# A change to a kernel

A Trainium2 kernel in raw Bass. Each change is traced through the code before it is run; then its result is given, and at the end why.

## The inputs

The reference program's inputs, by name, type and shape:

~~~text
x: float32 [4, 256, 256]
ctx_512: float32 [4, 256, 64]
g_xattn: float32 [1]
g_ffn: float32 [1]
L0_xattn_W0: float32 [8, 64, 32]
L0_xattn_a_self0: float32 [8, 32]
L0_xattn_a_neigh0: float32 [8, 32]
L0_xattn_b0: float32 [8, 32]
L0_xattn_W1: float32 [8, 256, 32]
L0_xattn_a_self1: float32 [8, 32]
L0_xattn_a_neigh1: float32 [8, 32]
L0_xattn_b1: float32 [8, 32]
L0_ffn_router_w: float32 [16, 256]
L0_ffn_router_bias: float32 [16]
L0_ffn_Wu: float32 [16, 256, 128]
L0_ffn_Wg: float32 [16, 256, 128]
L0_ffn_Wd: float32 [16, 128, 256]
L0_ffn_Su: float32 [1, 256, 256]
L0_ffn_Sg: float32 [1, 256, 256]
L0_ffn_Sd: float32 [1, 256, 256]
~~~

## The kernel

This version passes the check below. Parts that the changes do not touch are left out, as marked.

~~~python
from contextlib import ExitStack
import concourse.bass as bass
from concourse import mybir
F32 = mybir.dt.float32
F32R = mybir.dt.float32r
U32 = mybir.dt.uint32
I32 = mybir.dt.int32
ALU = mybir.AluOpType
ACT = mybir.ActivationFunctionType
AX = mybir.AxisListType
P = 128
HEADS, F_OUT = 8, 32
# ... lines 13 to 16 left out
EXPERTS, SHARED = 16, 2
STEPS = EXPERTS + SHARED
PAIRS = HEADS // 2
TOP = 2
X_SLOTS, Y_SLOTS, R_SLOTS = 7, 4, 8
LOT = 3
RAW_SLOTS = 6
UNITS = ((0, 0), (1, 0), (2, 0), (3, 0), (0, 1), (1, 1), (2, 1), (3, 1))
# ... lines 25 to 30 stand in the diff
    T = N // P
    C = D // P
    HF = HEADS * F_OUT
    HO = F_OUT + 1
    F_IN = ctx_t.shape[1]
    LAYERS = 2
    NU = len(UNITS)
    TOKENS = B * N
# ... lines 39 to 47 left out
    with ExitStack() as ctx:
        def sb(name, shape, dt=F32):
            return ctx.enter_context(nc.sbuf_tensor(name, shape, dt))
        def psum(name, shape):
            return ctx.enter_context(nc.psum_tensor(name, shape, F32))
        def sem(name):
            return ctx.enter_context(nc.semaphore(name))
        ident = sb("ident", [P, P])
        pick = sb("pick", [P, 3, HEADS])
        earlier = sb("earlier", [P, P], F32R)
# ... lines 58 to 81 left out
        gate = sb("gate", [P, 2])
# ... lines 83 to 90 left out
        down_w = sb("down_w", [P, STEPS, D])
        x_res = sb("x_res", [P, B, T, D])
# ... lines 93 to 108 left out
        rows_e = sb("rows_e", [P, N])
        rows_h = sb("rows_h", [P, N], F32R)
        rows_r = sb("rows_r", [P, 2, N], F32R)
        rows_t = sb("rows_t", [P, N])
        rows_q = sb("rows_q", [P, N])
        t_nat = sb("t_nat", [P, 2, C, 3, HEADS])
# ... lines 115 to 122 stand in the diff
        h1_t = sb("h1_t", [P, 2, C, N])
        n_var = sb("n_var", [P, B, T])
        n_rstd = sb("n_rstd", [P, B, T])
        n_shift = sb("n_shift", [P, B, T])
        x_hat = sb("x_hat", [P, 2, TOP, T, RW])
        x_hi = sb("x_hi", [P, B, C, N], F32R)
        x_lo = sb("x_lo", [P, B, C, N], F32R)
# ... lines 130 to 145 left out
        pos = sb("pos", [P, B, TOP, T], U32)
# ... lines 147 to 152 left out
        past = sb("past", [P, EXPERTS])
        n_past = sb("n_past", [P, 1])
# ... lines 155 to 160 stand in the diff
        th, hid_out = a_all[:, 0:2], a_all[:, 2:4]
        hid = w_prod
        x_in = mask_t[:].rearrange("p a c n -> p (a c n)")[:, 0:X_SLOTS * RW].rearrange("p (s w) -> p s w", w=RW)
# ... lines 164 to 170 stand in the diff
        ps_rows = psum("ps_rows", [P, 2, N])
        ps_feat = psum("ps_feat", [P, C, HF])
# ... lines 173 to 178 stand in the diff
        ps_xt = [ps_nat[:, 0, 0:N].rearrange("p (c q) -> p c q", c=C), ps_nat[:, 1, 0:N].rearrange("p (c q) -> p c q", c=C)]
        ps_ht = [ps_rows[:, 0, 0:P], ps_feat[:, 0, 0:P]]
        ps_y = [ps_pv[:, 0, :], ps_pv[:, 2, :]]
        x_landed = [sem(f"x{a}_landed") for a in range(B)]
        ctx_landed = [sem(f"ctx{a}_landed") for a in range(B)]
        gates_landed = sem("gates_landed")
# ... lines 185 to 191 stand in the diff
        gat_ready, masks_ready = sem("gat_ready"), sem("masks_ready")
        router_const, zeros_ready, zeroed = sem("router_const"), sem("zeros_ready"), sem("zeroed")
        up_hi_ready, up_ready = sem("up_hi_ready"), sem("up_ready")
        dve_step, pool_step = sem("dve_step"), sem("pool_step")
        m_var_ready, x_max_ready, m_scale_ready = sem("m_var_ready"), sem("x_max_ready"), sem("m_scale_ready")
        mask_ready, mask_turned, mask_t_ready = sem("mask_ready"), sem("mask_turned"), sem("mask_t_ready")
        xg_ready = sem("xg_ready")
        rows_ready, feat_ps, row_max_ready, row_terms = (sem("rows_ready"), sem("feat_ps"),
                                                         sem("row_max_ready"), sem("row_terms"))
        rows_exp, rows_r_ready, rows_t_ready = sem("rows_exp"), sem("rows_r_ready"), sem("rows_t_ready")
# ... lines 202 to 213 stand in the diff
        logits_ready, rexp_in, rexp_out = sem("logits_ready"), sem("rexp_in"), sem("rexp_out")
        rows_named, weighed_ready = sem("rows_named"), sem("weighed_ready")
        hot_ready, ranks_ready, pos_ready = sem("hot_ready"), sem("ranks_ready"), sem("pos_ready")
        scattered = [sem(f"scattered{a}") for a in range(B)]
# ... lines 218 to 222 left out
        y_sent = [sem(f"y_sent{i}") for i in range(Y_SLOTS)]
# ... lines 224 to 227 left out
        y_landed = [sem(f"y_landed{g}") for g in range(B)]
# ... lines 229 to 235 left out
        def graph_after(k, layer):
            a, i = unit(k)
            return a if i == layer else None
        def weights_of(k):
            n = {0: 0, 1: 1, 4: 2, 5: 3, 6: 4, 7: 5}.get(k)
            return range(LOT * n, LOT * n + LOT) if n is not None else ()
        @block.sync
        def _(sp):
            def load_graph(a):
                sp.dma_start(x_res[:, a], x_view[a]).then_inc(x_landed[a], 16)
                sp.dma_start(xc_t[0:F_IN, a, :], ctx_t[a]).then_inc(ctx_landed[a], 16)
            load_graph(0)
            sp.dma_start(w_raw[0][0:F_IN], w0.rearrange("(c p) n -> p c n", p=F_IN)).then_inc(gat_landed[0], 16)
            sp.dma_start(a_bc[0][0], a_self[0].partition_broadcast(P)).then_inc(gat_landed[0], 16)
            sp.dma_start(a_bc[0][1], a_neigh[0].partition_broadcast(P)).then_inc(gat_landed[0], 16)
            sp.dma_start(w_raw[0][F_IN:F_IN + 1, 0, :], b0.partition_broadcast(1)).then_inc(gat_landed[0], 16)
            load_graph(1)
            sp.dma_start(gate_raw[:], gates.partition_broadcast(P)).then_inc(gates_landed, 16)
            load_graph(2)
            sp.dma_start(w_raw[1][:], w1.rearrange("(c p) n -> p c n", p=P)).then_inc(gat_landed[1], 16)
            sp.dma_start(a_bc[1][0], a_self[1].partition_broadcast(P)).then_inc(gat_landed[1], 16)
            sp.dma_start(a_bc[1][1], a_neigh[1].partition_broadcast(P)).then_inc(gat_landed[1], 16)
            sp.dma_start(b1_bc[:], b1.partition_broadcast(P)).then_inc(gat_landed[1], 16)
            load_graph(3)
            sp.dma_start(rt_raw[:], router_t.rearrange("(c p) e -> p c e", p=P)).then_inc(router_landed, 16)
            sp.dma_start(rbias[:], router_bias.partition_broadcast(P)).then_inc(router_landed, 16)
# ... lines 262 to 267 left out
            def load_up(n):
                first = n * LOT
                if first >= RAW_SLOTS:
                    sp.wait_ge(up_ready, first - RAW_SLOTS + LOT)
                for k, (routed, shared) in enumerate(((wu, su), (wg, sg))):
                    slot = first % RAW_SLOTS
                    r = max(0, min(LOT, EXPERTS - first))
                    sp.dma_start(up_raw[:, slot:slot + r, k, :], routed[:, first:first + r, :]
                                 ).then_inc(up_landed[n], 16)
                    if r < LOT:
                        sp.dma_start(up_raw[:, slot + r:slot + LOT, k, :], shared).then_inc(up_landed[n], 16)
            for n in range(RAW_SLOTS // LOT):
                load_up(n)
            sp.wait_ge(zeros_ready, 1)
            for i in range(clears):
# ... lines 283 to 290 stand in the diff
                if j % 8 == 0:
# ... lines 292 to 294 left out
                if j == 0:
                    for a in range(B):
                        sp.wait_ge(scattered[a], 16 * TOP * T)
                if j >= X_SLOTS:
                    sp.wait_ge(y_row_ready, j - X_SLOTS + 1)
                    sp.wait_ge(y_ready, j - X_SLOTS + 1)
# ... lines 301 to 304 left out
            for i in range(Y_SLOTS):
                sp.wait_ge(y_sent[i], 16 * len(range(i, TILES, Y_SLOTS)))
            for g in range(0, B, 2):
                sp.dma_start(y_got[g].rearrange("p k f -> p (k f)"), y_view[g]).then_inc(y_landed[g], 16)
            for g in range(B):
                sp.wait_ge(rows_out, g + 1)
                sp.dma_start(out_view[g], x_res[:, g]).then_inc(out_stored, 16)
            sp.wait_ge(out_stored, 16 * B)
        @block.gpsimd
        def _(pool):
            steps = [0]
            def link(ins):
                ins.then_inc(pool_step, 1)
                steps[0] += 1
                pool.wait_ge(pool_step, steps[0])
            pool.memset(ident[:], 0.0).then_inc(pool_const, 1)
# ... lines 321 to 347 left out
            def rows_split(k):
                pool.wait_ge(rows_exp, k + 1)
                if k >= 2:
                    pool.wait_ge(edge_ready, PAIRS * (k - 1))
                pool.tensor_tensor(rows_r[:, k % 2], rows_e[:], rows_h[:].bitcast(F32), ALU.subtract
                                   ).then_inc(rows_r_ready, 1)
            def scale_features(k):
                i = UNITS[k][1]
                pool.wait_ge(raw_ready, k + 1)
                raw = feat_raw[:].rearrange("p c (h o) -> p c h o", h=HEADS)
                if i == 1:
                    pool.wait_ge(gat_landed[1], 64)
                    link(pool.tensor_tensor(feat_raw[:], feat_raw[:],
# ... lines 361 to 371 stand in the diff
                for t in range(T):
                    last = pool.tensor_scalar(n_shift[:, a, t:t + 1], meanvar[:, t, 0:1], n_rstd[:, a, t:t + 1],
                                              -1.0, ALU.mult, ALU.mult)
                last.then_inc(n_rstd_ready, 1)
            def name_rows(a):
# ... lines 377 to 383 stand in the diff
                pool.wait_ge(up_hi_ready, e + 1)
# ... lines 385 to 411 left out
            def send(j):
                pool.wait_ge(y_row_ready, j + 1)
                pool.wait_ge(y_ready, j + 1)
                pool.indirect_dma_start(
                    y_tok[:], bass.IndirectOffsetOnAxis(y_row[:, j % R_SLOTS:j % R_SLOTS + 1], 0),
                    y_sb[:, j % Y_SLOTS, :], None).then_inc(y_sent[j % Y_SLOTS], 16)
# ... lines 418 to 423 left out
                name_rows(a)
# ... lines 425 to 430 stand in the diff
                    mask_scale(k + 2)
                for e in weights_of(k):
                    if k == NU - 1 and e == STEPS - 1:
                        scatter(0)
                    low_part(e)
                if k + 1 < NU:
# ... lines 437 to 448 left out
        def _(act):
            def row_exps(k):
# ... lines 451 to 454 left out
                act.activation(r_bias[:], s, ACT.Identity, bias=t_room[:, 0:1], scale=-1.0).then_inc(row_terms, 1)
                act.activation(t_over[:], t, ACT.Relu, bias=s, scale=1.0 - SLOPE).then_inc(row_terms, 1)
                act.activation(own[:], s, ACT.Copy, scale=of_s[:, 0:1]).then_inc(row_terms, 1)
# ... lines 458 to 460 left out
                act.activation(rows_e[:], ps_rows[:, 0], ACT.Exp, bias=r_bias[:, 0:1]).then_inc(row_terms, 1)
                act.wait_ge(row_terms, 5 * k + 2)
# ... lines 463 to 468 stand in the diff
                act.wait_ge(t_bias_ready, k + 1)
                act.activation(rows_t[:], ps_rows[:, 1], ACT.Relu, bias=t_bias[:, 0:1], scale=t_scale[:, 0:1]
# ... lines 471 to 474 left out
                act.activation(rows_q[:], rows_t[:], ACT.Exp, bias=t_room[:, 0:1], scale=-1.0
                               ).then_inc(rows_q_ready, 1)
            def evict_features(k):
                act.wait_ge(feat_ps, k + 1)
                if k:
                    act.wait_ge(feat_ready, k)
                act.activation(feat_raw[:], ps_feat[:], ACT.Copy).then_inc(raw_ready, 1)
            def evict_t(k):
                act.wait_ge(t_ps, k + 1)
                if k >= 2:
                    act.wait_ge(p_done, HEADS * (k - 1))
# ... lines 486 to 513 stand in the diff
                    act.wait_ge(mask_turned, a)
                for t in range(T):
                    last = act.activation(mask[:, t], x_less[:, t], ACT.Exp, scale=m_scale[:, a, t:t + 1])
                last.then_inc(mask_ready, 1)
            def take_gate(a):
                act.wait_ge(m_scale_ready, a + 1)
                act.activation(x_res[:, a].rearrange("p t d -> p (t d)"), x_res[:, a].rearrange("p t d -> p (t d)"),
                               ACT.Identity, bias=less_gate[:, 0:1]).then_inc(xg_ready, 1)
            def high_part(e):
                act.wait_ge(up_landed[e // LOT], 32 if (e // LOT + 1) * LOT <= EXPERTS else 64)
                act.activation(up_hi[:, e].rearrange("p k f -> p (k f)"),
                               up_raw[:, e % RAW_SLOTS].rearrange("p k f -> p (k f)"), ACT.Copy
                               ).then_inc(up_hi_ready, 1)
# ... lines 527 to 530 left out
            def high(a):
                act.wait_ge(xhat_turned, a + 1)
                if a == 0:
                    act.wait_ge(zeroed, 16 * clears)
                act.activation(x_hi[:, a].rearrange("p c n -> p (c n)"), ps_mix, ACT.Copy
                               ).then_inc(hi_ready, 1)
            def hat(a):
                act.wait_ge(n_rstd_ready, a + 1)
# ... lines 539 to 545 stand in the diff
                last.then_inc(xhat_ready, 1)
            def copy_hat(a):
                act.wait_ge(xhat_ready, a + 1)
                act.activation(rows_of[a][:, 1, :, 0:D], rows_of[a][:, 0, :, 0:D], ACT.Copy
                               ).then_inc(xhat_copied, 1)
# ... lines 551 to 590 stand in the diff
                    act.wait_ge(ug_read, s - 1)
                act.activation(th[:, s % 2], ps_edge[s % 2][:, 0, :], ACT.Tanh, scale=0.5).then_inc(tanh_done, 1)
            def tile_high(j):
# ... lines 594 to 596 left out
                act.activation(xt_hi[:, j % 2], ps_xt[j % 2], ACT.Copy).then_inc(hi_done, 1)
            def tile_tanh(j):
# ... lines 599 to 601 left out
                act.activation(th_r[:, j % 2], ps_edge[j % 2][:, 0, 0:P], ACT.Tanh, scale=0.5).then_inc(th_done, 1)
            def tile_ht(j):
# ... lines 604 to 606 left out
                act.activation(ht_r[:, j % 2], ps_ht[j % 2], ACT.Copy).then_inc(hto_done, 1)
            def tile_y(j):
                act.wait_ge(y_done, j + 1)
                if j >= Y_SLOTS:
                    act.wait_ge(y_sent[j % Y_SLOTS], 16 * (j // Y_SLOTS))
                act.activation(y_sb[:, j % Y_SLOTS], ps_y[j % 2], ACT.Copy,
                               scale=x_in[:, j % X_SLOTS, D + 1:D + 2]).then_inc(y_ready, 1)
            act.wait_ge(gates_landed, 16)
            act.activation(gate[:], gate_raw[:], ACT.Tanh).then_inc(gate_ready, 1)
# ... lines 616 to 627 stand in the diff
            hat(3)
            route_exp(2)
            high(3)
            copy_hat(3)
            route_exp(3)
# ... lines 633 to 646 left out
            for i in range(Y_SLOTS):
                act.wait_ge(y_sent[i], 16 * len(range(i, TILES, Y_SLOTS)))
# ... lines 649 to 653 left out
        def _(dve):
# ... lines 655 to 660 left out
            def link(ins):
                mark(ins)
                settle()
# ... lines 664 to 680 left out
            def gat_weights(i, sides=(0, 1)):
                K, c = w_raw[i].shape[0], w_raw[i].shape[1]
                if i == 0:
                    K = F_IN
# ... lines 685 to 688 left out
                for side in sides:
# ... lines 690 to 694 left out
                    for cc in range(c):
                        to = w_rows[i][0:K, cc, side, :].rearrange("p (g q) -> p g q", g=GROUPS)[:, :, 0:8]
# ... lines 697 to 704 left out
            def moments(src, of_var, ready):
# ... lines 706 to 711 left out
                dve.tensor_scalar(of_var, meanvar[:, :, 1], EPS, None, ALU.add).then_inc(ready, 1)
            def mask_stats(a):
                dve.wait_ge(x_landed[a], 16)
                dve.tensor_reduce(x_max[:, a], x_res[:, a], AX.X, ALU.max).then_inc(x_max_ready, 1)
                moments(x_res[:, a], m_var[:, a], m_var_ready)
# ... lines 717 to 720 left out
                dve.tensor_reduce(row_max[:], ps_rows[:], AX.X, ALU.max).then_inc(row_max_ready, 1)
# ... lines 722 to 729 stand in the diff
                n = HEADS * k + h
                dve.wait_ge(edge_ready, n // 2 + 1)
# ... lines 732 to 762 stand in the diff
                    dve.wait_ge(n_rstd_ready, a)
                moments(x_res[:, a], n_var[:, a], n_var_ready)
            def low(a):
                dve.wait_ge(hi_ready, a + 1)
                dve.tensor_tensor(x_lo[:, a].rearrange("p c n -> p (c n)"), ps_mix,
# ... lines 768 to 789 left out
            def hot(a):
# ... lines 791 to 798 left out
                link(dve.tensor_tensor(both_hot[:], onehot[:, a, 0], onehot[:, a, 1], ALU.add))
                link(dve.tensor_tensor(seen[:, a + 1], seen[:, a].bitcast(F32), both_hot[:, 0].bitcast(F32), ALU.add))
                dve.tensor_tensor(seen[:, a + 1], seen[:, a + 1].bitcast(F32), both_hot[:, 1].bitcast(F32), ALU.add
                                  ).then_inc(hot_ready, 1)
            def weigh(a):
                dve.wait_ge(rexp_out, a + 1)
# ... lines 805 to 811 stand in the diff
                link(dve.tensor_tensor(r_sum[:], r_top[:, 0], r_top[:, 1], ALU.add))
                link(dve.reciprocal(r_inv[:], r_sum[:]))
                dve.scalar_tensor_tensor(rows_of[a][:, :, :, D + 1], r_top[:], 0.5,
                                         r_inv[:].unsqueeze(1).to_broadcast([P, TOP, T]), ALU.mult, ALU.mult
                                         ).then_inc(weighed_ready, 1)
            def positions(a):
                dve.wait_ge(ranks_ready, a + 1)
                ranks = ps_rank[:, 0:T * EXPERTS].rearrange("p (t e) -> p t e", t=T)
                link(dve.tensor_tensor(place[:], ranks, first_row[:].unsqueeze(1).to_broadcast([P, T, EXPERTS]),
# ... lines 821 to 849 left out
            def task(k, h):
                before, after = k - 1, k + 1
                done, gone, routed = (graph_after(k - n, 1) for n in (1, 2, 3))
                if h == 0 and 0 <= after < NU:
                    row_maxima(after)
                if h == 0 and routed is not None:
                    top_two_in(routed)
                if h == 1 and routed is not None:
                    top_two(routed)
                    hot(routed)
                if h == 2 and routed is not None:
                    weigh(routed)
                if h == 3 and routed is not None:
                    positions(routed)
                if k == 0 and h in (3, 5):
                    gat_weights(1, (h // 2 - 1,))
                if k == 0 and h == 7:
# ... lines 867 to 880 stand in the diff
                u, gt = ps_edge[s % 2][:, 0, :], ps_edge[s % 2][:, 1, :]
                dve.wait_ge(tanh_done, s + 1)
                dve.scalar_tensor_tensor(hid[:, s % 2], th[:, s % 2], 1.0, u, ALU.add, ALU.mult).then_inc(q_done, 1)
# ... lines 884 to 886 left out
                dve.scalar_tensor_tensor(hid_out[:, s % 2], hid[:, s % 2], 0.5, gt, ALU.mult, ALU.mult
# ... lines 888 to 900 left out
            def result_rows(j):
                if j >= R_SLOTS:
                    dve.wait_ge(y_sent[j % Y_SLOTS], 16 * ((j - R_SLOTS) // Y_SLOTS + 1))
                dve.tensor_tensor(y_row[:, j % R_SLOTS:j % R_SLOTS + 1], x_in[:, j % X_SLOTS, D:D + 1],
                                  spare[:, j % Y_SLOTS:j % Y_SLOTS + 1], ALU.max).then_inc(y_row_ready, 1)
            def tile_hid(j):
# ... lines 907 to 913 left out
                dve.tensor_tensor(h_r[:, j % 2], hid_r[:, j % 2], gt, ALU.mult).then_inc(h_done, 1)
            def bring(g, k):
# ... lines 916 to 920 left out
                last = dve.scalar_tensor_tensor(x_res[:, g], y_got[g][:, k].rearrange("p (t d) -> p t d", t=T),
                                                gate[:, 1:2], x_res[:, g], ALU.mult, ALU.add)
                if k == 0:
                    mark(last)
# ... lines 925 to 931 stand in the diff
            mask_stats(1)
# ... lines 933 to 935 left out
            for k in range(NU):
                for h in range(HEADS):
                    edge(k, h)
                    task(k, h)
# ... lines 940 to 950 stand in the diff
            top_two_in(2)
# ... lines 952 to 985 left out
        def _(pe):
            nat_free = [None, None, None]
            def take(bank, sem_of_reader, value):
                if nat_free[bank] is not None:
                    pe.wait_ge(*nat_free[bank])
                nat_free[bank] = (sem_of_reader, value)
            def four_turns(src, done):
                for t in range(T):
                    for c in range(C):
                        last = pe.transpose(ps_mix[:, c * N + t * P:c * N + (t + 1) * P],
                                            src[:, t, c * P:(c + 1) * P], ident[:])
                last.then_inc(done, 1)
            def turn_mask(a):
                pe.wait_ge(mask_ready, a + 1)
                take(0, mask_t_ready, a + 1)
                four_turns(mask, mask_turned)
            def rows(k):
# ... lines 1003 to 1006 left out
                else:
                    pe.wait_ge(h1_ready, a + 1)
# ... lines 1009 to 1017 left out
            def features(k):
                a, i = UNITS[k]
                take(2, raw_ready, k + 1)
                for t in range(T):
# ... lines 1022 to 1024 left out
                    else:
                        for c in range(C):
                            last = pe.matmul(ps_feat[:, t], h1_t[:, a % 2, c, t * P:(t + 1) * P], w_raw[1][:, c, :],
                                             start=(c == 0), stop=(c == C - 1))
# ... lines 1029 to 1035 stand in the diff
                                     pick[:].rearrange("p j h -> p (j h)"), start=True, stop=True)
                last.then_inc(t_ps, 1)
            def edges(k, j):
                n = PAIRS * k + j
                if j == 0:
                    pe.wait_ge(rows_r_ready, k + 1)
                if n >= 2:
                    pe.wait_ge(p_done, 2 * (n - 1))
                for h in range(2 * j, 2 * j + 2):
# ... lines 1045 to 1078 stand in the diff
                four_turns(rows_of[a][:, 0], xhat_turned)
            def route(a):
# ... lines 1081 to 1083 left out
                take(2, rexp_in, a + 1)
                for t in range(T):
                    parts = [(x_hi, rt_hi), (x_lo, rt_hi), (x_hi, rt_lo)]
                    todo = [(c, l, r) for c in range(C) for l, r in parts]
# ... lines 1088 to 1091 left out
            def ranks(a):
# ... lines 1093 to 1095 left out
                else:
                    pe.wait_ge(rows_q_ready, NU)
# ... lines 1098 to 1102 left out
                if a == B - 1:
                    last = pe.matmul(ps_rank[:, T * EXPERTS:(T + 1) * EXPERTS], ones[:], seen[:, B], start=True,
                                     stop=True)
                last.then_inc(ranks_ready, 1)
            def turn_table():
                pe.wait_ge(table_ready, 1)
                take(2, table_i_ready, 1)
                for k in range(2):
                    last = pe.matmul(ps_route[0:1, k * P:(k + 1) * P], table[:, k:k + 1], ident[:], start=True, stop=True)
                last.then_inc(table_turned, 1)
# ... lines 1113 to 1135 stand in the diff
                    pe.wait_ge(h_done, TILES)
                if s >= 2:
                    pe.wait_ge(ug_read, s - 1)
                for k in range(2):
                    parts = [(up_hi, x_hi), (up_hi, x_lo), (up_lo, x_hi)]
                    todo = [(c, w, m) for c in range(C) for w, m in parts]
                    for j, (c, w, m) in enumerate(todo):
                        last = pe.matmul(ps_edge[s % 2][:, k, :], w[:, e, k, c * P:(c + 1) * P],
# ... lines 1144 to 1168 left out
            def tile_up(j, e):
# ... lines 1170 to 1174 left out
                to = ps_edge[j % 2][:, 0, :].rearrange("p (k f) -> p k f", k=2)
# ... lines 1176 to 1179 left out
            def turn_h(j):
# ... lines 1181 to 1183 left out
                pe.transpose(ps_ht[j % 2], h_r[:, j % 2], ident[:]).then_inc(ht_done, 1)
# ... lines 1185 to 1195 left out
            spread_t(0)
            turn_mask(0)
# ... lines 1198 to 1200 left out
            for k in range(NU):
# ... lines 1202 to 1214 stand in the diff
            route(2)
            turn_hat(3)
# ... lines 1217 to 1226 left out
            _, experts = nc.values_load_multi_w_load_instructions(
                table_i[0:1, 0, 0:TILES], engines=[mybir.EngineType.PE], min_val=0, max_val=EXPERTS - 1,
# ... lines 1229 to 1234 stand in the diff
                    turn_tile(j + 1)
# ... lines 1236 to 1289 left out
~~~

## The check

Each version is built for the chip and then run in the instruction-level simulator with its race detector on. The run must end, and the outputs must be finite and agree with the reference within bounds. A version can fail by a data race, a semaphore race, a deadlock, NaN or inf, wrong values, a read of memory that it has not written, or a refusal by the build. The simulator fills memory that was never written with NaN and refuses most reads of bytes that still belong to an earlier tile.

## Change 1, to the kernel above

~~~diff
--- before.py
+++ after.py
@@ -25,6 +25,9 @@
 MASK_SLOT = {-1: 0, 0: 1, 1: 2, 2: 3}
 SLOT = {u: k for k, u in enumerate(UNITS)}
 GROUPS = 4
+QUAD = 4
+GATE_SLOT = {2: (0,), 3: (1, 2), 4: (3,)}
+LATE_DOWN = (8, 16)
 def flamingo_block(nc, x, ctx_t, gates, w0, w1, a_self, a_neigh, b0, b1, router_t, router_bias,
                    wu, wg, su, sg, wd, sd, out):
     B, N, D = x.shape
@@ -115,8 +118,8 @@
         feat_raw = sb("feat_raw", [P, C, HF])
         feat = sb("feat", [P, 2, C, HEADS, HO])
         prob = sb("prob", [P, 4, C, N])
-        pv_t = sb("pv_t", [P, PAIRS, N])
-        inv_sum = sb("inv_sum", [P, T, HEADS])
+        y_sb = sb("y_sb", [P, Y_SLOTS, N])
+        f_sum, w_inv = y_sb[:, 0:2], y_sb[:, 2:4]
         z = sb("z", [P, T, HF])
         earlier_f = z[:, 0, 0:P]
         att = sb("att", [P, T, HF])
@@ -155,6 +158,7 @@
         off_row = sb("off_row", [P, 1])
         table = sb("table", [P, 2])
         table_i = sb("table_i", [1, 2, TILES + 1], I32)
+        terms = [prob[:], down_w[:, LATE_DOWN[0]:LATE_DOWN[1], :].rearrange("p (a c) n -> p a c n", c=C)]
         last_hat = prob[:].rearrange("p a c n -> p (a c n)")[:, 0:TOP * T * RW].rearrange(
             "p (k t w) -> p k t w", k=TOP, t=T)
         rows_of = [x_hat[:, 0], x_hat[:, 1], x_hat[:, 0], last_hat]
@@ -164,7 +168,6 @@
         xt_hi, xt_lo = (sel_row[:, 4 * i:4 * i + 4, :].rearrange("p (b c) q -> p b c q", b=2) for i in range(2))
         th_r, hid_r = (mask[:, i, :].rearrange("p (b q) -> p b q", b=2) for i in range(2))
         h_r, ht_r = (x_less[:, i, :].rearrange("p (b q) -> p b q", b=2) for i in range(2))
-        y_sb = pv_t
         y_got = [t[:].rearrange("p a c n -> p (a c n)").rearrange("p (g k f) -> p g k f", g=2, k=TOP)[:, i]
                  for t in (prob, mask_t) for i in range(2)]
         ps_edge = [psum(f"ps_edge{i}", [P, 2, N]) for i in range(2)]
@@ -173,6 +176,7 @@
         ps_pv = psum("ps_pv", [P, PAIRS, N])
         ps_nat = psum("ps_nat", [P, T, 512])
         ps_mix = ps_nat[:, 0, :]
+        ps_sum, ps_weight = ps_pv[:, 0:2], ps_pv[:, 2:4]
         ps_route = ps_feat[:].rearrange("p c f -> p (c f)")
         ps_rank = ps_rows[:].rearrange("p c f -> p (c f)")
         ps_acc = [ps_pv[:, T * i:T * (i + 1)] for i in range(2)]
@@ -185,7 +189,7 @@
         gat_landed = [sem(f"gat{i}_landed") for i in range(LAYERS)]
         router_landed = sem("router_landed")
         up_landed = [sem(f"up_landed{i}") for i in range(STEPS // LOT)]
-        down_landed = sem("down_landed")
+        down_landed, late_down_landed = sem("down_landed"), sem("late_down_landed")
         out_stored = sem("out_stored")
         pool_const, const_ready = sem("pool_const"), sem("const_ready")
         gate_ready, rt_ready = sem("gate_ready"), sem("rt_ready")
@@ -202,12 +206,11 @@
         rows_q_ready, t_ps, t_nat_ready = sem("rows_q_ready"), sem("t_ps"), sem("t_nat_ready")
         t_bias_ready = sem("t_bias_ready")
         raw_ready, weight_ready, feat_ready = sem("raw_ready"), sem("weight_ready"), sem("feat_ready")
-        pv_zeroed, edge_ready, p_done, pv_done = (sem("pv_zeroed"), sem("edge_ready"), sem("p_done"),
-                                                  sem("pv_done"))
-        pv_out, pv_turned = [sem(f"pv_out{i}") for i in range(2)], sem("pv_turned")
-        elu_exp = sem("elu_exp")
-        z_done, elu_act, elu_sum, z_turned, h1_ready = (sem("z_done"), sem("elu_act"), sem("elu_sum"),
-                                                        sem("z_turned"), sem("h1_ready"))
+        edge_ready, p_done, sums_done, quad_done = (sem("edge_ready"), sem("p_done"), sem("sums_done"),
+                                                    sem("quad_done"))
+        f_sum_out, inv_ready = sem("f_sum_out"), sem("inv_ready")
+        z_done, elu_step, elu_act, h1_ready, att_turned = (sem("z_done"), sem("elu_step"), sem("elu_act"),
+                                                           sem("h1_ready"), sem("att_turned"))
         x2_ready, n_var_ready, n_rstd_ready = sem("x2_ready"), sem("n_var_ready"), sem("n_rstd_ready")
         xhat_ready, xhat_turned, xhat_copied = sem("xhat_ready"), sem("xhat_turned"), sem("xhat_copied")
         hi_ready, lo_ready = sem("hi_ready"), sem("lo_ready")
@@ -283,8 +286,11 @@
                 clear(i)
             for n in range(RAW_SLOTS // LOT, STEPS // LOT):
                 load_up(n)
-            sp.dma_start(down_w[:, 0:EXPERTS, :], wd).then_inc(down_landed, 16)
             sp.dma_start(down_w[:, EXPERTS:STEPS, :], sd).then_inc(down_landed, 16)
+            sp.dma_start(down_w[:, 0:LATE_DOWN[0], :], wd[:, 0:LATE_DOWN[0], :]).then_inc(down_landed, 16)
+            sp.wait_ge(quad_done, 2 * NU)
+            sp.dma_start(down_w[:, LATE_DOWN[0]:LATE_DOWN[1], :], wd[:, LATE_DOWN[0]:LATE_DOWN[1], :]
+                         ).then_inc(late_down_landed, 16)
             sp.wait_ge(table_i_ready, 1)
             x_of = [None]
             def load_tile(j):
@@ -361,11 +367,19 @@
                                             b1_bc[:].unsqueeze(1).to_broadcast([P, C, HF]), ALU.add))
                 pool.wait_ge(weight_ready, k + 1)
                 if k >= 2:
-                    pool.wait_ge(pv_done, PAIRS * (k - 1))
+                    pool.wait_ge(quad_done, 2 * (k - 1))
                 weight = feat[:, k % 2, :, :, F_OUT:HO]
                 pool.tensor_tensor(feat[:, k % 2, :, :, 0:F_OUT], raw,
                                    weight.to_broadcast([P, C, HEADS, F_OUT]), ALU.mult
                                    ).then_inc(feat_ready, 1)
+            def weigh_sums(k):
+                pool.wait_ge(inv_ready, k + 1)
+                pool.wait_ge(f_sum_out, k + 1)
+                if k and UNITS[k - 1][1] == 0:
+                    pool.wait_ge(h1_ready, k)
+                elif k:
+                    pool.wait_ge(att_turned, k - SLOT[(0, 1)])
+                pool.tensor_tensor(z[:], f_sum, w_inv, ALU.mult).then_inc(z_done, 1)
             def norm_rstd(a):
                 pool.wait_ge(n_var_ready, a + 1)
                 link(pool.tensor_tensor(n_rstd[:, a], n_var[:, a], minus_half[:], ALU.pow))
@@ -377,7 +391,7 @@
                 if a == 2:
                     pool.wait_ge(scattered[0], 16 * TOP * T)
                 if a == B - 1:
-                    pool.wait_ge(pv_done, PAIRS * NU)
+                    pool.wait_ge(quad_done, 2 * NU)
                 pool.iota(rows_of[a][:, :, :, D], pattern=[[T, TOP], [1, T]], base=Y_SLOTS * P + a * TOP * N,
                           channel_multiplier=TOP * T, allow_small_or_imprecise_dtypes=True).then_inc(rows_named, 1)
             def low_part(e):
@@ -425,6 +439,8 @@
             for k in range(NU):
                 if graph_after(k - 2, 1) is not None:
                     norm_rstd(graph_after(k - 2, 1))
+                if k:
+                    weigh_sums(k - 1)
                 if k + 1 < NU:
                     rows_split(k + 1)
                 if k + 2 < B:
@@ -463,6 +479,7 @@
                 act.activation(top[:], t, ACT.Identity, bias=t_over[:, 0:1], scale=SLOPE).then_inc(row_terms, 1)
                 act.wait_ge(row_terms, 5 * k + 4)
                 act.activation(rows_h[:], rows_e[:], ACT.Copy, scale=kind[:, 1:2]).then_inc(rows_exp, 1)
+            def row_scales(k):
                 act.wait_ge(row_terms, 5 * k + 5)
                 act.activation(t_bias[:], top[:], ACT.Identity, bias=own[:, 0:1], scale=of_top[:, 0:1]
                                ).then_inc(t_bias_ready, 1)
@@ -486,28 +503,25 @@
                     act.wait_ge(weight_ready, k - 1)
                 act.activation(t_nat[:, k % 2].rearrange("p c j h -> p (c j h)"),
                                ps_nat[:, 1, 0:C * 3 * HEADS], ACT.Copy).then_inc(t_nat_ready, 1)
-            def evict_pv(k, half):
-                act.wait_ge(pv_done, PAIRS * k + 2 * half + 2)
+            def evict_sums(k):
+                act.wait_ge(sums_done, 2 * k + 2)
                 if k:
-                    act.wait_ge(pv_turned, k)
-                act.activation(pv_t[:, 2 * half:2 * half + 2], ps_pv[:, 2 * half:2 * half + 2], ACT.Copy
-                               ).then_inc(pv_out[half], 1)
-            def elu(k):
-                act.wait_ge(z_done, k + 1)
-                turned = sum(1 for b, l in UNITS[:k] if l == 0)
-                if turned:
-                    act.wait_ge(z_turned, turned)
-                if k - turned:
-                    act.wait_ge(x2_ready, k - turned)
-                act.activation(att[:], z[:], ACT.Exp).then_inc(elu_exp, 1)
-                act.wait_ge(elu_exp, k + 1)
-                act.activation(z[:], z[:], ACT.Relu).then_inc(elu_act, 1)
-            def evict_h1(a):
-                act.wait_ge(z_turned, a + 1)
-                if a >= 2:
-                    act.wait_ge(feat_ps, SLOT[(a - 2, 1)] + 1)
-                act.activation(h1_t[:, a % 2].rearrange("p c n -> p (c n)"), ps_mix, ACT.Copy, bias=-1.0
-                               ).then_inc(h1_ready, 1)
+                    act.wait_ge(z_done, k)
+                act.activation(f_sum, ps_sum, ACT.Copy).then_inc(f_sum_out, 1)
+            elu_steps = [0]
+            def elu(k, halves=slice(0, 2)):
+                act.wait_ge(z_done, k + (halves.stop if k == NU - 1 else 1))
+                if k and UNITS[k - 1][1] == 0:
+                    act.wait_ge(h1_ready, k)
+                elif k:
+                    act.wait_ge(att_turned, k - SLOT[(0, 1)])
+                act.activation(att[:, halves], z[:, halves], ACT.Relu, scale=-1.0).then_inc(elu_step, 1)
+                elu_steps[0] += 1
+                act.wait_ge(elu_step, elu_steps[0])
+                last = act.activation(att[:, halves], att[:, halves], ACT.Exp, scale=-1.0)
+                if UNITS[k][1] == 1:
+                    last = act.activation(z[:, halves], z[:, halves], ACT.Relu)
+                last.then_inc(elu_act, 1)
             def mask_exp(a):
                 act.wait_ge(m_scale_ready, a + 1)
                 if a:
@@ -539,7 +553,7 @@
                 if a == 2:
                     act.wait_ge(scattered[0], 16 * TOP * T)
                 if a == B - 1:
-                    act.wait_ge(pv_done, PAIRS * NU)
+                    act.wait_ge(quad_done, 2 * NU)
                 for t in range(T):
                     last = act.activation(rows_of[a][:, 0, t, 0:D], x_res[:, a, t], ACT.Identity,
                                           bias=n_shift[:, a, t:t + 1], scale=n_rstd[:, a, t:t + 1])
@@ -551,40 +565,46 @@
             def route_exp(a):
                 act.wait_ge(rexp_in, a + 1)
                 act.activation(r_exp[:], r_exp[:], ACT.Exp).then_inc(rexp_out, 1)
-            def task(k, h):
+            def slot(k):
                 before, after = k - 1, k + 1
                 gone, routed = graph_after(k - 2, 1), graph_after(k - 3, 1)
-                if h == 0 and graph_after(k - 2, 0) is not None:
-                    evict_h1(graph_after(k - 2, 0))
-                if h == 1 and 0 <= before < NU:
-                    evict_pv(before, 1)
-                if h == 1 and 0 <= after < NU:
+                highs = list(weights_of(k))
+                if 0 <= before:
+                    evict_sums(before)
+                if after < NU:
                     row_exps(after)
-                if h == 2 and k in MASK_SLOT:
+                if routed is not None:
+                    route_exp(routed)
+                if gone is not None:
+                    hat(gone)
+                if after < NU:
+                    row_scales(after)
+                if 0 <= before:
+                    elu(before)
+                if 0 <= k and after < NU:
+                    evict_features(after)
+                if highs:
+                    high_part(highs[0])
+                if k in MASK_SLOT:
                     mask_exp(MASK_SLOT[k])
-                    take_gate(MASK_SLOT[k])
-                if h == 2 and routed is not None:
-                    route_exp(routed)
-                if h == 2 and gone is not None:
-                    hat(gone)
-                if h == 5 and gone is not None and after == NU:
+                if gone is not None and after == NU:
                     high(gone)
-                if h == 5 and 0 <= before < NU:
-                    elu(before)
-                if h == 5 and 0 <= after < NU:
+                if after < NU:
                     evict_t(after)
-                if h == 5 and k in MASK_SLOT:
+                if gone is not None and after < NU:
+                    high(gone)
+                if gone is not None:
+                    copy_hat(gone)
+                if highs:
+                    high_part(highs[1])
+                if k in MASK_SLOT:
                     evict_mask(MASK_SLOT[k])
-                if h == 5 and gone is not None:
-                    if after < NU:
-                        high(gone)
-                    copy_hat(gone)
-                if h == 6 and 0 <= after < NU:
+                if k < 0:
                     evict_features(after)
-                if h == 7 and 0 <= k < NU:
-                    evict_pv(k, 0)
-                if h in (3, 4, 7) and weights_of(k):
-                    high_part(weights_of(k)[(3, 4, 7).index(h)])
+                for a in GATE_SLOT.get(k, ()):
+                    take_gate(a)
+                if highs:
+                    high_part(highs[2])
             def gate_tanh(s):
                 act.wait_ge(up_done, s + 1)
                 if s >= 2:
@@ -616,12 +636,11 @@
             act.activation(less_gate[:], gate_raw[:, 0:1], ACT.Tanh, scale=-1.0).then_inc(gate_ready, 1)
             act.wait_ge(gate_ready, 2)
             for k in range(-1, NU):
-                for h in range(HEADS):
-                    task(k, h)
-            evict_pv(NU - 1, 1)
+                slot(k)
             route_exp(1)
+            elu(NU - 1, slice(0, 1))
             hat(2)
-            elu(NU - 1)
+            elu(NU - 1, slice(1, 2))
             high(2)
             copy_hat(2)
             gate_tanh(0)
@@ -722,8 +741,9 @@
             def feature_weights(k):
                 dve.wait_ge(t_nat_ready, k + 1)
                 if k >= 2:
-                    dve.wait_ge(pv_done, PAIRS * (k - 1))
-                dve.tensor_tensor(feat[:, k % 2, :, :, F_OUT], t_nat[:, k % 2, :, 1, :], t_nat[:, k % 2, :, 2, :],
+                    dve.wait_ge(quad_done, 2 * (k - 1))
+                ps_t = ps_nat[:, 1, 0:C * 3 * HEADS].rearrange("p (c j h) -> p c j h", c=C, j=3)
+                dve.tensor_tensor(feat[:, k % 2, :, :, F_OUT], ps_t[:, :, 1, :], t_nat[:, k % 2, :, 2, :],
                                   ALU.max).then_inc(weight_ready, 1)
             def edge(k, h):
                 a, i = UNITS[k]
@@ -732,31 +752,36 @@
                 if h == 0:
                     dve.wait_ge(t_nat_ready, k + 1)
                     dve.wait_ge(mask_t_ready, a + 1)
-                if n >= 4:
-                    dve.wait_ge(pv_done, n // 2 - 1)
+                if k:
+                    dve.wait_ge(quad_done, 2 * (k - 1) + h // QUAD + 1)
                 for c in range(C):
-                    last = dve.scalar_tensor_tensor(prob[:, n % 4, c, :], ps_edge[n // 2 % 2][:, h % 2, :],
+                    last = dve.scalar_tensor_tensor(terms[h // QUAD][:, h % QUAD, c, :], ps_edge[n // 2 % 2][:, h % 2, :],
                                                     t_nat[:, k % 2, c, 0, h:h + 1], mask_t[:, a, c, :],
                                                     ALU.max, ALU.mult)
                 last.then_inc(p_done, 1)
-            def normalise(k):
-                dve.wait_ge(pv_turned, k + 1)
-                pv = ps_nat[:].rearrange("p t (h o) -> p t h o", h=HEADS)
-                link(dve.reciprocal(inv_sum[:].unsqueeze(3), pv[:, :, :, F_OUT:HO]))
+            def invert(k):
+                dve.wait_ge(quad_done, 2 * k + 2)
                 if k:
-                    dve.wait_ge(elu_sum, k)
-                dve.tensor_tensor(z[:].rearrange("p t (h o) -> p t h o", h=HEADS), pv[:, :, :, 0:F_OUT],
-                                  inv_sum[:].unsqueeze(3).to_broadcast([P, T, HEADS, F_OUT]), ALU.mult
-                                  ).then_inc(z_done, 1)
-            def add_elu(k):
-                a, i = UNITS[k]
+                    dve.wait_ge(z_done, k)
+                dve.reciprocal(w_inv, ps_weight).then_inc(inv_ready, 1)
+            def normalise_last(half):
+                dve.wait_ge(quad_done, 2 * NU - 1 + half)
+                dve.wait_ge(z_done, NU - 1 + half)
+                dve.wait_ge(att_turned, B - 1)
+                link(dve.reciprocal(w_inv[:, half], ps_pv[:, 2 * half + 1]))
+                dve.tensor_tensor(z[:, half], ps_pv[:, 2 * half], w_inv[:, half], ALU.mult).then_inc(z_done, 1)
+            def next_layer(k):
+                a = UNITS[k][0]
                 dve.wait_ge(elu_act, k + 1)
-                dve.scalar_tensor_tensor(att[:], att[:], 1.0, z[:], ALU.min, ALU.add).then_inc(elu_sum, 1)
-                if i == 1:
-                    dve.wait_ge(elu_sum, k + 1)
-                    dve.wait_ge(xg_ready, a + 1)
-                    dve.scalar_tensor_tensor(x_res[:, a], att[:], gate[:, 0:1], x_res[:, a],
-                                             ALU.mult, ALU.add).then_inc(x2_ready, 1)
+                if a >= 2:
+                    dve.wait_ge(feat_ps, SLOT[(a - 2, 1)] + 1)
+                dve.scalar_tensor_tensor(h1_t[:, a % 2], att[:], -1.0, z[:], ALU.add, ALU.max).then_inc(h1_ready, 1)
+            def gated(a):
+                dve.wait_ge(att_turned, a + 1)
+                dve.wait_ge(xg_ready, a + 1)
+                bank = 1 if a == B - 1 else 0
+                dve.scalar_tensor_tensor(x_res[:, a], ps_nat[:, bank].rearrange("p (t d) -> p t d", t=T), gate[:, 0:1],
+                                         x_res[:, a], ALU.mult, ALU.add).then_inc(x2_ready, 1)
             def norm_stats(a):
                 dve.wait_ge(x2_ready, a + 1)
                 if a:
@@ -805,7 +830,7 @@
                 if a == 2:
                     dve.wait_ge(scattered[0], 16 * TOP * T)
                 if a == B - 1:
-                    dve.wait_ge(pv_done, PAIRS * NU)
+                    dve.wait_ge(quad_done, 2 * NU)
                 link(dve.tensor_tensor(weighed[:], onehot[:, a],
                                        r_exp[:].unsqueeze(1).to_broadcast([P, TOP, T, EXPERTS]), ALU.mult))
                 link(dve.tensor_reduce(r_top[:], weighed[:], AX.X, ALU.add))
@@ -867,14 +892,16 @@
                     mask_stats(3)
                 if k == 1 and h == 3:
                     router_weights()
-                if h == 4 and 0 <= before < NU:
-                    normalise(before)
+                if h == 2 and 0 <= before:
+                    invert(before)
                 if h == (6 if after < NU else 5) and gone is not None:
                     low(gone)
-                if h == 6 and 0 <= before < NU:
-                    add_elu(before)
-                if h == 6 and 0 <= after < NU:
+                if h == 6 and graph_after(before, 0) is not None:
+                    next_layer(before)
+                if h == 7 and after < NU:
                     feature_weights(after)
+                if h == 7 and done is not None:
+                    gated(done)
                 if h == 7 and done is not None and after < NU:
                     norm_stats(done)
             def shared_step(s):
@@ -925,7 +952,6 @@
                 else:
                     last.then_inc(rows_out, 1)
             dve.memset(xc_t[F_IN:F_IN + 1], 1.0).then_inc(const_ready, 1)
-            dve.memset(ps_pv[:], 0.0).then_inc(pv_zeroed, 1)
             mask_stats(0)
             row_masks()
             gat_weights(0)
@@ -940,11 +966,12 @@
             top_two_in(1)
             top_two(1)
             hot(1)
+            normalise_last(0)
             norm_stats(2)
             weigh(1)
-            normalise(NU - 1)
+            normalise_last(1)
             positions(1)
-            add_elu(NU - 1)
+            gated(3)
             norm_stats(3)
             low(2)
             shared_step(0)
@@ -1029,7 +1056,7 @@
                 last.then_inc(feat_ps, 1)
             def spread_t(k):
                 pe.wait_ge(rows_q_ready, k + 1)
-                take(1, t_nat_ready, k + 1)
+                take(1, weight_ready, k + 1)
                 W = 3 * HEADS
                 for c in range(C):
                     last = pe.matmul(ps_nat[:, 1, c * W:(c + 1) * W], rows_q[:, c * P:(c + 1) * P],
@@ -1045,34 +1072,41 @@
                     last = pe.matmul(ps_edge[n % 2][:, h % 2, :], sel_row[:, h, :], rows_r[:, k % 2, :],
                                      start=True, stop=True)
                 last.then_inc(edge_ready, 1)
-            def weighted(k, j):
-                n = PAIRS * k + j
-                pe.wait_ge(p_done, 2 * (n + 1))
-                if j == 0:
+            def sums(k, q):
+                pe.wait_ge(p_done, HEADS * k + QUAD * (q + 1))
+                if q == 0:
                     pe.wait_ge(feat_ready, k + 1)
-                    if k == 0:
-                        pe.wait_ge(pv_zeroed, 1)
-                if j % 2 == 0 and k:
-                    pe.wait_ge(pv_out[j // 2], k)
+                to_f, to_w = (q, 2 + q) if k < NU - 1 else (2 * q, 2 * q + 1)
+                if k:
+                    pe.wait_ge(f_sum_out, k)
+                if k == NU - 1:
+                    pe.wait_ge(inv_ready, k)
+                heads = range(QUAD * q, QUAD * (q + 1))
                 for c in range(C):
-                    for h in range(2 * j, 2 * j + 2):
-                        at = 64 * (h % 2)
-                        last = pe.matmul(ps_pv[at:at + HO, j, :], feat[:, k % 2, c, h, :],
-                                         prob[:, (HEADS * k + h) % 4, c, :], start=(c == 0), stop=(c == C - 1))
-                last.then_inc(pv_done, 1)
-            def turn_pv(k):
-                for half in range(2):
-                    pe.wait_ge(pv_out[half], k + 1)
-                take(0, z_done, k + 1)
-                take(1, z_done, k + 1)
-                for t in range(T):
-                    for j in range(PAIRS):
-                        last = pe.transpose(ps_nat[:, t, j * P:(j + 1) * P], pv_t[:, j, t * P:(t + 1) * P], ident[:])
-                last.then_inc(pv_turned, 1)
-            def turn_z(k, a):
-                pe.wait_ge(elu_sum, k + 1)
-                take(0, h1_ready, a + 1)
-                four_turns(att, z_turned)
+                    for h in heads:
+                        at = F_OUT * (h % QUAD)
+                        last = pe.matmul(ps_pv[at:at + F_OUT, to_f, :], feat[:, k % 2, c, h, 0:F_OUT], terms[q][:, h % QUAD, c, :],
+                                         start=(c == 0), stop=(c == C - 1))
+                last.then_inc(sums_done, 1)
+                if k:
+                    pe.wait_ge(inv_ready, k)
+                for c in range(C):
+                    for h in heads:
+                        at = F_OUT * (h % QUAD)
+                        last = pe.matmul(ps_pv[at:at + F_OUT, to_w, :],
+                                         feat[:, k % 2, c, h, F_OUT:HO].to_broadcast([P, F_OUT]),
+                                         terms[q][:, h % QUAD, c, :], start=(c == 0), stop=(c == C - 1))
+                last.then_inc(quad_done, 1)
+            def turn_elu(k, a):
+                bank = 1 if a == B - 1 else 0
+                take(bank, x2_ready, a + 1)
+                for g in range(C):
+                    pe.wait_ge(elu_act, k + 1 + (g if k == NU - 1 else 0))
+                    for t in range(T):
+                        to = ps_nat[:, bank, t * HF + g * P:t * HF + (g + 1) * P]
+                        pe.matmul(to, att[:, g, t * P:(t + 1) * P], ident[:], start=True, stop=False)
+                        last = pe.matmul(to, z[:, g, t * P:(t + 1) * P], ident[:], start=False, stop=True)
+                last.then_inc(att_turned, 1)
             def turn_hat(a):
                 pe.wait_ge(xhat_ready, a + 1)
                 take(0, lo_ready, a + 1)
@@ -1113,23 +1147,26 @@
             def task(k, j):
                 before, after, later = k - 1, k + 1, k + 2
                 gone, routed = graph_after(k - 2, 1), graph_after(k - 3, 1)
-                if j == 0 and 0 <= before < NU:
-                    turn_pv(before)
                 if j == 0 and routed is not None:
                     ranks(routed)
-                if j == 1 and gone is not None:
-                    turn_hat(gone)
-                if j == 1 and after < NU:
+                if j == 0 and after < NU:
                     features(after)
-                    spread_t(after)
-                if j == 1 and k in MASK_SLOT:
-                    turn_mask(MASK_SLOT[k])
+                if j == 1:
+                    if gone is not None:
+                        turn_hat(gone)
+                    sums(k, 0)
+                    if after < NU:
+                        spread_t(after)
+                if j == 2 and graph_after(before, 1) is not None:
+                    turn_elu(before, graph_after(before, 1))
                 if j == 2 and later < NU:
                     rows(later)
+                if j == 2 and k in MASK_SLOT:
+                    turn_mask(MASK_SLOT[k])
                 if j == 2 and gone is not None:
                     route(gone)
-                if j == 3 and graph_after(before, 0) is not None:
-                    turn_z(before, graph_after(before, 0))
+                if j == 3:
+                    sums(k, 1)
             def up(s):
                 g, e = s // SHARED, EXPERTS + s % SHARED
                 if EARLY <= s < EARLY + 2:
@@ -1202,13 +1239,12 @@
                 for j in range(PAIRS):
                     if j + 2 < PAIRS:
                         edges(k, j + 2)
-                    weighted(k, j)
-                    if j + 2 >= PAIRS and k + 1 < NU:
+                    elif k + 1 < NU:
                         edges(k + 1, j + 2 - PAIRS)
                     task(k, j)
-            turn_pv(NU - 1)
             ranks(1)
             turn_hat(2)
+            turn_elu(NU - 1, B - 1)
             pe.wait_ge(up_ready, STEPS)
             pe.wait_ge(down_landed, 32)
             up(0)
@@ -1229,6 +1265,7 @@
                 skip_runtime_bounds_check_because="tables() takes the smaller of it and the last expert")
             down(2)
             down(3)
+            pe.wait_ge(late_down_landed, 16)
             turn_tile(0)
             for j in range(TILES + 2):
                 if j + 1 < TILES:
~~~

### Trace

1. Hunks in order.
- QUAD=4, GATE_SLOT and LATE_DOWN=(8,16) are new.
- y_sb [P,4,N] replaces pv_t. f_sum is y_sb slots 0-1, w_inv slots 2-3. inv_sum goes.
- terms = prob and down_w[:,8:16].
- ps_sum and ps_weight are ps_pv halves.
- Semaphores: late_down_landed, sums_done, quad_done, f_sum_out, inv_ready, elu_step and att_turned come in; the pv_* group, elu_exp, elu_sum and z_turned go.
- SP: the `down_w` load is in three parts, the last behind quad_done.
- Pool: weigh_sums writes z.
- ACT: row_scales split off, evict_sums, a new elu, `slot(k)` in place of `task(k, h)`.
- DVE: feature_weights reads PSUM; edge writes terms; invert, normalise_last, next_layer, gated. The ps_pv memset goes.
- PE: sums and turn_elu replace weighted, turn_pv and turn_z; the task order changes.

2. Shapes. The views fit N=D=HF=256, T=C=2. ps_pv is 4·256·4 = 4096 B, two banks: slots 0-1 in one (call it V0), slots 2-3 in the other (V1). `down_w[:, 8:16, :]` gives [P,4,2,256], the shape of prob. z [P,2,256] matches f_sum and w_inv. SBUF does not grow.

3. Accumulation groups in sums. Does one head's start clear another's bits? Heads go to partitions 0, 32, 64, 96, one quadrant each, M=32. For q=0, c=0 starts four quadrants and c=1 adds to each. The q=1 starts clear bits of finished q=0 data only. At k=7, (to_f,to_w) = (0,1) shares V0, but F finishes both c before W starts. The Trainium skill's PSUM page says first_mm clears bits, not data, over bank × written quadrants, so this holds. All 128 partitions are written, so the removed memset leaves nothing unwritten. Start partition 96 is a legal column tile. The stationary `.to_broadcast([P, F_OUT])` repeats a [P,1] column: a plain step-0 read.

4. ps_pv collisions. ACT `evict_sums(k)` reads V0 after `sums_done >= 2k+2`, while PE may still write W to V1: different banks. DVE `invert(k)` reads V1 after `quad_done >= 2k+2`. PE re-enters V0 after `f_sum_out >= k` and V1 after `inv_ready >= k`. At k=7 V0 receives W and V1 receives F; `if k == NU - 1: pe.wait_ge(inv_ready, k)` covers V1 first. `normalise_last(0)` reads slots 0,1 (V0) after quad_done 15 while PE fills V1; half 1 waits for 16. slot(7) evicts unit 6 only, so ACT never reads unit 7. Later `down` writes to ps_acc follow turn_elu(7), which waits for elu_act 9, behind z_done 9, behind both reads.

5. terms reuse. edge(k,h) waits `quad_done >= 2*(k-1) + h//QUAD + 1`: k=1,h=0 → 1 (sums(0,0)); k=1,h=4 → 2; k=7,h=7 → 14. Each matches the reader of that half. The late DMA waits for 16, and last_hat writers wait for 16 too. SP stands at that wait only after every load_up, so weights are not starved. down_landed gets 2·16 = 32 as waited; shared steps need experts 16-17 only. PE waits for late_down_landed before the first tile.

6. f_sum, w_inv, z. evict_sums(k) waits z_done k; invert(k) waits z_done k. weigh_sums(k) waits inv_ready k+1, f_sum_out k+1 and the previous reader of z: h1_ready k for k=1..4, att_turned 1 and 2 for k=5,6. Could z_done be met by the wrong increment? Pool makes 1..7; DVE makes 8 after waiting for 7, and 9 after waiting for 8. elu(7) waits 8, then 9, and turn_elu waits elu_act 8, then 9, after 7 earlier increments. normalise_last waits att_turned 3 before touching z. ACT's y_sb writes come after its wait for z_done 9.

7. Values. elu forms att = exp(-relu(-z)) = exp(min(z,0)). Layer 0: max(att-1, z) equals ELU, since e^z-1 ≥ z. Layer 1: PE sums att.T and relu(z).T, which is ELU+1; the surplus gate is cancelled by take_gate's `less_gate` bias. Does the moved take_gate still precede gated? gated(0) runs at DVE k=5 and take_gate(0) at slot 2; the fourth is at slot 4, and xg_ready guards each. Feature order 128g + 32(h%4) + f equals 32h+f, as h1_t and x_res expect. In turn_elu each start=True group ends before the next.

8. ps_nat banks. spread_t takes bank 1 against weight_ready, the later of its two readers, and feature_weights waits t_nat_ready, so ACT and DVE do not overlap there. t_nat row 2 still comes from SBUF, so DVE has one PSUM input. turn_elu takes bank 0, and bank 1 for graph 3, whose previous taker is spread_t(7), covered by weight_ready 8. Bank 0 then serves turn_hat(2) separately.

9. h1_t reuse. next_layer(2) at DVE (3,6) needs feat_ps 5; features(4) is at PE (3,0), and rows(4) ran at (2,2). next_layer(3) needs feat_ps 6, features(5) at (4,0). No reader is left behind.

10. Does the new order deadlock? Middle trip k=6.
- PE j=0: features(7) needs rexp_in only if a route took bank 2. None has by k=5, as graph_after(3,1) is None; route(0) comes at k=6, j=2.
- PE j=1: edges(6,3), then turn_hat(0), needing hat(0) in slot 6, behind row_exps(7), behind row_maxima(7) at h=0. sums(6,0) needs p_done 52 and inv_ready 6, from DVE h=2. spread_t(7) needs row_scales(7).
- PE j=2: edges(7,0) needs p_done 54. turn_elu(5) needs lo_ready 1 from DVE h=6, which needs edges(6,3), already issued, and high(0), behind evict_t(7), whose t_ps came at j=1.
- ACT elu(5) needs weigh_sums(5), which needs DVE h=2.
- DVE h=7: feature_weights(7), then gated(1), whose turn is now possible.
- PE j=3: edges(7,1) and sums(6,1) both need p_done 56.
All advance.

11. k=7 and the tail. ranks(0) needs hot at h=1. low(1) at h=5 needs high(1), placed before the absent evict_t. turn_elu(6) follows. Then PE turn_hat(2) needs hat(2), which ACT issues between the elu halves; DVE norm_stats(2) precedes it, after normalise_last(0). turn_elu(7) needs elu's second half, after normalise_last(1), which needs only quad_done 16. gated(3), then low(2), find ACT's high(2) free to run. No cycle appears.

12. First trip. slot(-1) does row_exps(0), row_scales(0), mask_exp(0), evict_t(0), evict_mask(0), evict_features(0), the old relative order; evict_features(1) comes in slot 0 behind features(1) at PE (0,0). earlier_f lies in z and its users are left out; z is first written after inv_ready 1 and f_sum_out 1, well into the DVE and ACT streams.

13. Weighing. No fault was found. The riskiest access is the k=7 re-mapping of ps_pv, closed by `pe.wait_ge(inv_ready, k)` and `quad_done, 2 * NU - 1 + half`. Next is z shared by four engines, closed by the h1_ready and att_turned waits. What remains uncertain is the left-out lines and builder rules on the column tile at 96. The forecast is a pass.

Verdict before the run: it passes the check (chance of passing: 82 in 100).

### Result

The version passed the check. It also gave the right result on a Trainium2 chip.

## Why change 1 passed

A near version failed with a data race:

~~~text
PsumBankConflict: PSUM bank conflict (core 0): DVE READ(ps_pv) and the earlier PE WRITE(ps_pv) both use PSUM bank 5, partitions 0-31, and nothing orders them: the earlier instruction is PE instruction #458 and engine DVE is only synchronized with PE instructions through #445.
Prior Instruction I-3261 :  PE Matmult out=[dt.float32@ps_pv_set+768:[[1024, 32], [1, 256]]] in=[dt.float32@down_w_set+2304:[[4608, 128], [1, 256]], dt.float32@feat_set+956:[[1056, 128], [0, 32]]] start_tensor_calc=False stop_tensor_calc=True tile_size=(128, 32) tile_position=(0, 0) 
[cut]
~~~

From that version to this one:

~~~diff
--- before.py
+++ after.py
@@ -769,6 +769,6 @@
                 dve.wait_ge(z_done, NU - 1 + half)
                 dve.wait_ge(att_turned, B - 1)
-                link(dve.reciprocal(w_inv[:, half], ps_weight[:, half]))
-                dve.tensor_tensor(z[:, half], ps_sum[:, half], w_inv[:, half], ALU.mult).then_inc(z_done, 1)
+                link(dve.reciprocal(w_inv[:, half], ps_pv[:, 2 * half + 1]))
+                dve.tensor_tensor(z[:, half], ps_pv[:, 2 * half], w_inv[:, half], ALU.mult).then_inc(z_done, 1)
             def next_layer(k):
                 a = UNITS[k][0]
@@ -1077,11 +1077,14 @@
                 if q == 0:
                     pe.wait_ge(feat_ready, k + 1)
+                to_f, to_w = (q, 2 + q) if k < NU - 1 else (2 * q, 2 * q + 1)
                 if k:
                     pe.wait_ge(f_sum_out, k)
+                if k == NU - 1:
+                    pe.wait_ge(inv_ready, k)
                 heads = range(QUAD * q, QUAD * (q + 1))
                 for c in range(C):
                     for h in heads:
                         at = F_OUT * (h % QUAD)
-                        last = pe.matmul(ps_sum[at:at + F_OUT, q, :], feat[:, k % 2, c, h, 0:F_OUT], terms[q][:, h % QUAD, c, :],
+                        last = pe.matmul(ps_pv[at:at + F_OUT, to_f, :], feat[:, k % 2, c, h, 0:F_OUT], terms[q][:, h % QUAD, c, :],
                                          start=(c == 0), stop=(c == C - 1))
                 last.then_inc(sums_done, 1)
@@ -1091,5 +1094,5 @@
                     for h in heads:
                         at = F_OUT * (h % QUAD)
-                        last = pe.matmul(ps_weight[at:at + F_OUT, q, :],
+                        last = pe.matmul(ps_pv[at:at + F_OUT, to_w, :],
                                          feat[:, k % 2, c, h, F_OUT:HO].to_broadcast([P, F_OUT]),
                                          terms[q][:, h % QUAD, c, :], start=(c == 0), stop=(c == C - 1))
~~~

The tightest place is unit 7. `normalise_last(0)` reads PSUM on DVE once `quad_done` is 15, while PE may already run `sums(7, 1)`. The deciding line is `to_f, to_w = (q, 2 + q) if k < NU - 1 else (2 * q, 2 * q + 1)`. It puts quad 0 in slots 0 and 1, one 2 KiB bank, and quad 1 in slots 2 and 3, the next. `normalise_last` reads the matching slots.

The near version kept sums in slots 0-1 and weights in 2-3. Its message shows a PE write at `ps_pv_set+768`, slot 3, with moving data from `down_w_set` (`terms[1]`) and a `[0, 32]` stationary step: a weight matmul of quad 1. `feat_set+956` is 528+264+132+32, so k is odd, c=1, h=4; unit 7 is likely. The message does not name the DVE instruction. It is likely the reciprocal of `ps_weight[:, half]` with half 0, slot 2 in the same bank. Different bytes do not help.

The rule is on the Trainium skill's PSUM page, "PSUM bank collisions raise a hardware error": guard by bank × quadrant. The message applies it to partitions 0-31. The near version on a chip: not run.

Quad 1's entry to the second bank was already behind `inv_ready` 7, waited before quad 0's weights.

The trace in hindsight. The forecast was right. Step 4 decided it: it placed the early read in one bank and quad 1 in the other, the very point on which the near version broke. One step is false in part. Step 11: `normalise_last(1)`, "which needs only quad_done 16"; the code also waits `z_done` 8 and `att_turned` 3, as step 6 had it. Both are met by then, through `normalise_last(0)`, so its finding stands. The other counts hold: 14, 52, 54, 56, and `feat_ps` 5 and 6. The pass settles the builder doubts of step 13: the column tile at 96 builds, as does the step-0 stationary operand of step 3. Step 12 left the users of `earlier_f` open, since their lines are left out.

To carry over. When a reader is allowed in after half of a producer's work, map every slot it reads and every slot the other half still writes to a 2 KiB PSUM bank and quadrant; disjoint slots within one bank are not enough.
